# Regrouped DMA traffic of the sync engine in the attention phase: block round trip through DRAM scratch, value loads in quarters, order of the modulation load

A Trainium2 kernel in raw Bass, reviewed for correctness before it was run.

## The reference

~~~python
import numpy as np
import jax
import jax.numpy as jnp
def _softmax(x, axis=-1):
    return jax.nn.softmax(x, axis=axis)
def _gelu(x):
    return jax.nn.gelu(x, approximate=True)
def _silu(x):
    return jax.nn.silu(x)
def _sigmoid(x):
    return jax.nn.sigmoid(x)
def _layernorm(x, axis=-1, eps=1e-05):
    m = jnp.mean(x, axis=axis, keepdims=True)
    v = jnp.var(x, axis=axis, keepdims=True)
    return (x - m) / jnp.sqrt(v + eps)
def _scatter_add(tgt, idx, src, axis=0):
    return tgt.at[idx].add(src)
def _segment_sum(src, seg, n):
    return jax.ops.segment_sum(src, seg, n)
kernel_name = 'mk_cond_resid_d2_seqx_r2_b4e9fa'
def setup_inputs(seed: int=0):
    np.random.seed(seed)
    _w = jnp.asarray
    def _rec_inputs():
        import jax
        import jax.numpy as jnp
        _rk = jax.random.key(seed)
        x = -0.0002928 + 1 * jax.random.normal(jax.random.fold_in(_rk, 1), (8, 512, 512), jnp.float32)
        _lenS = 512 - jax.random.randint(jax.random.fold_in(_rk, 7), (8,), 0, max(1, 512 // 4) + 1, jnp.int32)
        _lenS2 = 512 - jax.random.randint(jax.random.fold_in(_rk, 8), (8,), 0, max(1, 512 // 4) + 1, jnp.int32)
        cond_256 = -0.106481 + 1.03144 * jax.random.normal(jax.random.fold_in(_rk, 12), (8, 128), jnp.float32)
        _validS = jnp.arange(512)[None, :] < _lenS[:, None]
        _validS2 = jnp.arange(512)[None, :] < _lenS2[:, None]
        _causal = jnp.tril(jnp.ones((512, 512), dtype=bool))
        mask_SxS_bk1 = jnp.broadcast_to(_validS[0:1, :], (512, 512))
        return (x, cond_256, mask_SxS_bk1)
    x, cond_256, mask_SxS_bk1 = _rec_inputs()
    def _L0_cond_setup():
        import jax, jax.numpy as jnp
        import numpy as np
        EPS = 1e-06
        key = jax.random.key(seed)
        ks = jax.random.split(key, 8)
        B, S, E, C = (2, 1024, 512, 128)
        x = jax.random.normal(ks[0], (B, S, E), dtype=jnp.float32)
        mask = jnp.triu(jnp.ones((S, S), dtype=bool), k=1)
        conditioning = jax.random.normal(ks[1], (B, C), dtype=jnp.float32)
        sc = 1.0 / np.sqrt(E)
        Wq = jax.random.normal(ks[2], (E, E), dtype=jnp.float32) * sc
        Wk = jax.random.normal(ks[3], (E, E), dtype=jnp.float32) * sc
        Wv = jax.random.normal(ks[4], (E, E), dtype=jnp.float32) * sc
        Wo = jax.random.normal(ks[5], (E, E), dtype=jnp.float32) * sc
        rms_scale = jnp.ones((E,), dtype=jnp.float32)
        Wc = jax.random.normal(ks[6], (2 * E, C), dtype=jnp.float32) * 0.02
        bc = jax.random.normal(ks[7], (2 * E,), dtype=jnp.float32) * 0.02
        return {'x': x, 'mask': mask, 'conditioning': conditioning, 'Wq': Wq, 'Wk': Wk, 'Wv': Wv, 'Wo': Wo, 'rms_scale': rms_scale, 'Wc': Wc, 'bc': bc}
    _L0_cond_all = _L0_cond_setup()
    _L0_cond_in = {k: v for k, v in _L0_cond_all.items() if k in ('Wq', 'Wk', 'Wv', 'Wo', 'rms_scale', 'Wc', 'bc')}
    del _L0_cond_all
    def _L1_cond_setup():
        import jax, jax.numpy as jnp
        import numpy as np
        EPS = 1e-08
        def hamilton(q1, q2):
            w1, x1, y1, z1 = (q1[..., i, :] for i in range(4))
            w2, x2, y2, z2 = (q2[..., i, :] for i in range(4))
            w = w1 * w2 - x1 * x2 - y1 * y2 - z1 * z2
            x = w1 * x2 + x1 * w2 + y1 * z2 - z1 * y2
            y = w1 * y2 - x1 * z2 + y1 * w2 + z1 * x2
            z = w1 * z2 + x1 * y2 - y1 * x2 + z1 * w2
            return jnp.stack([w, x, y, z], axis=-2)
        def _normalize(q):
            return q / jnp.sqrt(jnp.sum(q * q, axis=0, keepdims=True) + EPS)
        key = jax.random.key(seed)
        k1, k2, k3, k4 = jax.random.split(key, 4)
        B, T, d_model = (4, 2048, 512)
        quat_dim = d_model // 4
        x = jax.random.normal(k1, (B, T, d_model), dtype=jnp.float32)
        q_left = jax.random.normal(k2, (4, quat_dim), dtype=jnp.float32)
        q_right = jax.random.normal(k3, (4, quat_dim), dtype=jnp.float32)
        spectral_gate = jax.random.uniform(k4, (1, 1, 1, quat_dim), dtype=jnp.float32)
        return {'x': x, 'q_left': q_left, 'q_right': q_right, 'spectral_gate': spectral_gate}
    _L1_cond_all = _L1_cond_setup()
    _L1_cond_in = {k: v for k, v in _L1_cond_all.items() if k in ('q_right', 'spectral_gate')}
    del _L1_cond_all
    return {'x': x, 'cond_256': cond_256, 'mask_SxS_bk1': mask_SxS_bk1, 'L0_cond_Wq': _L0_cond_in['Wq'], 'L0_cond_Wk': _L0_cond_in['Wk'], 'L0_cond_Wv': _L0_cond_in['Wv'], 'L0_cond_Wo': _L0_cond_in['Wo'], 'L0_cond_rms_scale': _L0_cond_in['rms_scale'], 'L0_cond_Wc': _L0_cond_in['Wc'], 'L0_cond_bc': _L0_cond_in['bc'], 'L1_cond_q_right': _L1_cond_in['q_right'], 'L1_cond_spectral_gate': _L1_cond_in['spectral_gate']}
def reference(x, cond_256, mask_SxS_bk1, L0_cond_Wq, L0_cond_Wk, L0_cond_Wv, L0_cond_Wo, L0_cond_rms_scale, L0_cond_Wc, L0_cond_bc, L1_cond_q_right, L1_cond_spectral_gate):
    import jax
    import jax.numpy as jnp
    def _L0_cond_ref(x, mask, conditioning, Wq, Wk, Wv, Wo, rms_scale, Wc, bc):
        import jax, jax.numpy as jnp
        import numpy as np
        EPS = 1e-06
        B, S, E = x.shape
        H = 16
        D = E // H
        scale = D ** (-0.5)
        def proj(W):
            return (x @ W.T).reshape(B, S, H, D).transpose(0, 2, 1, 3)
        q, k, v = (proj(Wq), proj(Wk), proj(Wv))
        scores = jnp.einsum('bhsd,bhtd->bhst', q, k) * scale
        scores = jnp.where(mask[None, None, :, :], -jnp.inf, scores)
        attn = jax.nn.softmax(scores, axis=-1)
        out = jnp.einsum('bhst,bhtd->bhsd', attn, v)
        out = out.transpose(0, 2, 1, 3).reshape(B, S, E)
        out = out @ Wo.T
        rms = jnp.sqrt(jnp.mean(out * out, axis=-1, keepdims=True) + EPS)
        xn = out / rms * rms_scale
        mod = jax.nn.silu(conditioning) @ Wc.T + bc
        shift, sc = jnp.split(mod, 2, axis=-1)
        xn = xn * (1.0 + sc[:, None, :]) + shift[:, None, :]
        return xn
    def _L1_cond_ref(x, q_left, q_right, spectral_gate):
        import jax, jax.numpy as jnp
        import numpy as np
        EPS = 1e-08
        def hamilton(q1, q2):
            w1, x1, y1, z1 = (q1[..., i, :] for i in range(4))
            w2, x2, y2, z2 = (q2[..., i, :] for i in range(4))
            w = w1 * w2 - x1 * x2 - y1 * y2 - z1 * z2
            x = w1 * x2 + x1 * w2 + y1 * z2 - z1 * y2
            y = w1 * y2 - x1 * z2 + y1 * w2 + z1 * x2
            z = w1 * z2 + x1 * y2 - y1 * x2 + z1 * w2
            return jnp.stack([w, x, y, z], axis=-2)
        def _normalize(q):
            return q / jnp.sqrt(jnp.sum(q * q, axis=0, keepdims=True) + EPS)
        B, T, d_model = x.shape
        quat_dim = d_model // 4
        x_quat = x.reshape(B, T, 4, quat_dim)
        x_spectral = jnp.fft.fft(x_quat, axis=1)
        x_filtered = jnp.fft.ifft(x_spectral * spectral_gate, axis=1).real.astype(x.dtype)
        q_left_n = _normalize(q_left)
        q_right_n = _normalize(q_right)
        conj_sign = jnp.array([1.0, -1.0, -1.0, -1.0], dtype=x.dtype)[:, None]
        q_right_conj = q_right_n * conj_sign
        x_right = hamilton(x_filtered, q_right_conj)
        x_rotated = hamilton(q_left_n, x_right)
        return x_rotated.reshape(B, T, d_model)
    x = x + _L0_cond_ref(x, mask_SxS_bk1, cond_256, L0_cond_Wq, L0_cond_Wk, L0_cond_Wv, L0_cond_Wo, L0_cond_rms_scale, L0_cond_Wc, L0_cond_bc)
    x = x + _L1_cond_ref(x, cond_256, L1_cond_q_right, L1_cond_spectral_gate)
    return x
_drawn_inputs = setup_inputs
def setup_inputs(seed=0):
    import zlib
    import numpy as np
    out = dict(_drawn_inputs(seed))
    spreads = {'L0_cond_rms_scale': (1.0, 0.2)}
    factors = {'L0_cond_bc': 2.863}
    for name, (base, spread) in spreads.items():
        noise = np.random.default_rng([zlib.crc32(name.encode()), seed]).standard_normal(out[name].shape)
        drawn = base * np.exp(spread * noise) if base else spread * noise
        out[name] = jnp.asarray(drawn.astype(out[name].dtype))
    for name, factor in factors.items():
        out[name] = (out[name] * factor).astype(out[name].dtype)
    return out
~~~

## The kernel before

This version passed the check below.

Parts that the change does not touch are left out, as marked.

~~~python
from contextlib import ExitStack
import concourse.bass as bass
from concourse import mybir
ALU = mybir.AluOpType
ACT = mybir.ActivationFunctionType
AX_X = mybir.AxisListType.X
F32 = mybir.dt.float32
F32R = mybir.dt.float32r
BF16 = mybir.dt.bfloat16
U8 = mybir.dt.uint8
P = 128
B, S, E = 8, 512, 512
H, D = 16, 32
C = 128
KC = E // P
TC = S // P
HG = P // D
NG = H // HG
U = B * NG
TILES = TC * HG
N = U * TILES
RING, SLOTS = 10, HG + 1
EARLY = ((4, range(0, 3)), (5, range(3, 6)), (6, range(6, 9)))
EARLY_END = 9
SCORE_AHEAD, MASK_AHEAD, EXP_AHEAD = 7, 5, 2
SCORE_BANKS, TURN_BANKS = 3, 3
ALL, HALVES = tuple(range(TC)), ((0, 1), (2, 3))
GROUPS = [(u, ALL) for u in range(U - 2)] + [(u, half) for half in HALVES for u in (U - 2, U - 1)]
V = len(GROUPS)
BLOCK_PLACES = (1, 2, 4, 5)
BLOCKS_AT = (1, 2, 2, 3)
def tiles_of_group(chunks):
    tiles = [(i, c) for i in range(HG) for c in chunks]
    if chunks == ALL:
        blocked, tiles = tiles[:TC], tiles[TC:]
        for place, tile in zip(BLOCK_PLACES, blocked):
            tiles.insert(place, tile)
    return tiles
ORDER = [(v, u, i, c) for v, (u, chunks) in enumerate(GROUPS) for i, c in tiles_of_group(chunks)]
SIZE = [HG * len(chunks) for _, chunks in GROUPS]
FIRST = [sum(SIZE[:v]) for v in range(V + 1)]
KIND = ["early"] * NG + ["whole"] * (U - 2 - NG) + ["half"] * 4
GROUP_OF = {(u, c): v for v, (u, chunks) in enumerate(GROUPS) for c in chunks}
VALUES_AT = {'early': 2, 'whole': 2, 'half': 1}
SCALE_TURN_AT = {'early': 4, 'whole': 4, 'half': 1}
INVERT_AT = {'early': 1, 'whole': 1, 'half': 0}
SPREAD_AT = {"half": 1}
SCALE_OUT_AT = {'early': 4, 'whole': 4, 'half': 2}
NORM_AT = {'early': 6, 'whole': 6, 'half': 4}
HI_AT = {"half": 6}
LO_AT = {'half': 6}
SCORES = {'early': (1, 2, 1, 0, 1, 0, 0, 3, 1, 1, 1, 0, 2, 0, 2, 1), 'whole': (1, 2, 1, 0, 1, 0, 0, 3, 1, 1, 1, 0, 2, 0, 2, 1), 'half': (1,) * 8}
MASKS = {'early': (2, 3, 0, 0, 1, 1, 0, 2, 1, 2, 0, 1, 0, 1, 1, 1), 'whole': (2, 3, 0, 0, 1, 1, 0, 2, 1, 2, 0, 1, 0, 1, 1, 1), 'half': (0, 1, 2, 2, 1, 1, 1, 0)}
EXPS = {'early': (0, 6, 0, 1, 0, 0, 0, 2, 0, 2, 1, 0, 2, 0, 0, 2), 'whole': (0, 6, 0, 1, 0, 0, 0, 2, 0, 2, 1, 0, 2, 0, 0, 2), 'half': (0, 2, 1, 1, 1, 2, 0, 1)}
BY_ACT = {'early': '1--0--1011011011', 'whole': '1--0--1011011011', 'half': '01010011'}
BY_ACT = "".join(BY_ACT[kind] for kind in KIND)
TURNS = [n - BY_ACT[:n].count("-") for n in range(len(BY_ACT) + 1)]
PARTS_AT = (4, 4, 5, 5, 7, 7, 10, 13, 13, 15, 15, 15)
HELD_AT = {c: [(c, at) for at in PARTS_AT] for c in range(TC)}
HELD_OUT = {(c + 1, 1): c for c in range(TC)}
CHUNKS, LATE = TC * B - 3, (TC * B - 3, TC * B - 2, TC * B - 1)
POOL_GROUPS, LATE_X = V - 5, TC * (B - 1)
PROJECT_AT = {m: [(m + NG, at) for at in PARTS_AT] for m in range(CHUNKS - 3)}
# ... lines 64 to 67 left out
LATE_SHIFTS = {V - 4: (V - 4 - NG,), V - 3: (V - 3 - NG, LATE_X), V - 2: (LATE_X + 1, LATE_X + 2), V - 1: (LATE_X + 3,)}
SQUARE = {(m + NG + 1, 0 if KIND[m + NG + 1] == "whole" else 0): m for m in range(CHUNKS - 1)} | {(V - 1, 2): CHUNKS - 1}
RESCALE = {(m + NG + 1, 3 if KIND[m + NG + 1] == "whole" else 1): m for m in range(CHUNKS - 1)} | {(V - 1, 2): CHUNKS - 1}
WARM = 10
MASKED = 1e30
QSCALE = -float(D) ** -0.5
RMS_EPS, NORM_EPS = 1e-6, 1e-8
def f32(ap):
    return ap.bitcast(F32)
class Rows:
    def __init__(self, nc, ctx, scr):
        self.q = ctx.enter_context(nc.sbuf_tensor("q_rows", [P, 2, HG, S], F32R))
        self.k = ctx.enter_context(nc.sbuf_tensor("k_rows", [P, 2, HG, S], F32R))
        self.q_in = [ctx.enter_context(nc.semaphore(f"q_in{i}")) for i in range(2)]
        self.k_in = [ctx.enter_context(nc.semaphore(f"k_in{i}")) for i in range(2)]
        self.last_k_in = ctx.enter_context(nc.semaphore("last_k_in"))
        self.scr = scr
    def load_q(self, sp, u, r):
        sp.dma_start(f32(self.q[r::HG, u % 2]),
                     self.scr["q"][u, r % 2].rearrange("(i d) t -> d i t", d=D)).then_inc(self.q_in[u % 2], 16)
    def load_k(self, sp, u, r):
        sp.dma_start(f32(self.k_of(u)[r::HG]),
                     self.scr["k"][u, r // 2].rearrange("(i d) t -> d i t", d=D)).then_inc(
                         self.last_k_in if u == U - 1 else self.k_in[u % 2], 16)
    def k_of(self, u):
        return self.last_k if u == U - 1 else self.k[:, u % 2]
class Scores:
    def __init__(self, nc, ctx, rows, mask_bias, probs, score_ps):
        self.rows, self.mask_bias, self.probs, self.ps = rows, mask_bias, probs, score_ps
        self.den = ctx.enter_context(nc.sbuf_tensor("den", [P, 2, HG, TC], F32))
        self.least = ctx.enter_context(nc.sbuf_tensor("least", [P, 32], F32))
        self.scored, self.masked, self.exped, self.turned, self.blocked, self.inverted, self.spread, self.passed = [
            ctx.enter_context(nc.semaphore(n))
# ... lines 101 to 131 left out
class Kept:
    def __init__(self, nc, ctx):
        def sb(name, shape, dt):
            return ctx.enter_context(nc.sbuf_tensor(name, shape, dt))
        self.o_hi = sb("o_hi", [P, 2, NG, S], F32R)
        self.o_lo = sb("o_lo", [P, 2, NG, S], F32R)
        self.values = sb("v_sb", [P, 2, TC, E], F32R)
        self.mod = sb("mod_b", [P, 2, 2 * E], F32)
        self.v_in = [ctx.enter_context(nc.semaphore(f"v_in{i}")) for i in range(2)]
# ... lines 141 to 143 left out
def projections(nc, held, block, banks, xT, wT, scr, raw, setup, rows, scores, late, kept, done, wo_hi, wo_lo, mask,
                condT, cond, wcT, bc, rms_scale, q_right, gate, mod_scr, mask_bias, rot, ident):
    with ExitStack() as ctx:
        def sb(name, shape, dt):
            return ctx.enter_context(nc.sbuf_tensor(name, shape, dt))
        def sem(name):
            return held.enter_context(nc.semaphore(name))
# ... lines 151 to 200 left out
        VT, QKT = TC, 2 * NG
        TASKS = VT + QKT
        W_ORDER = (2, 0, 1, 3)
        LOADED = 16 * 8
        @block.sync
        def _(sp):
# ... lines 207 to 229 left out
            def store_v(b, c):
                sp.wait_ge(v_copied, VT * b + c + 1)
                sp.dma_start(scr["v"][b, c], v_out[:, c, :]).then_inc(v_stored[c], 16)
            def store_qk(b, which, g):
                sp.wait_ge(qk_lo_ready, QKT * b + NG * which + g + 1)
                to = scr["qk"[which]][b * NG + g]
                sp.dma_start(to[0], late[:, g, :]).then_inc(qk_stored[g], 16)
                sp.dma_start(to[1], late[:, 4 + g, :]).then_inc(qk_stored[g], 16)
            def batch(b, p, more, unit=None):
                for c in range(TC) if unit != 1 else ():
# ... lines 240 to 244 left out
                for which in range(2):
# ... lines 246 to 261 left out
                    if unit == 1 and which == 1:
                        for c in range(TC):
                            sp.wait_ge(v_stored[c], 16 * (B - 1))
                        sp.wait_ge(projected, TASKS * b + NG)
                        sp.dma_start(f32(kept.values[:, 0]), scr["v"][0].rearrange("c p e -> p c e")).then_inc(
                            kept.v_in[0], 16)
            batch(0, 0, True)
            batch(1, 1, True)
# ... lines 270 to 386 left out
        def _(pe):
# ... lines 388 to 392 left out
            def first_values():
# ... lines 394 to 403 left out
                for c in range(VT):
                    t = slice(c * P, (c + 1) * P)
                    pe.matmul(proj[:, c, :], x_hi[:, 0, KC - 1, t], w_hi[2][:, KC - 1, :], start=False, stop=False)
                    pe.matmul(proj[:, c, :], x_hi[:, 0, KC - 1, t], w_lo[2][:, KC - 1, :], start=False, stop=False)
# ... lines 408 to 417 left out
            def batch(b, p, first=False, last=False):
# ... lines 419 to 422 left out
                for c in range(VT) if not (first or last) else ():
                    pe.wait_ge(qk_lo_ready, QKT * b - 4 + c + 1)
                    t = slice(c * P, (c + 1) * P)
                    passes(proj[:, c, :], lambda k: x_hi[:, p, k, t], lambda k: x_lo[:, p, k, t],
                           lambda k: w_hi[2][:, k, :], lambda k: w_lo[2][:, k, :])
                for m in range(QKT):
# ... lines 429 to 435 left out
                    if first and m == NG:
                        pe.wait_ge(w_lo_ready, 1)
                    e = slice((m % NG) * P, (m % NG + 1) * P)
                    passes(proj[:, m % 4, :], lambda k: w_hi[w][:, k, e], lambda k: w_lo[w][:, k, e],
                           lambda k: x_hi[:, p, k, :], lambda k: x_lo[:, p, k, :], second=first and m == 0)
# ... lines 441 to 458 left out
        def _(pool):
# ... lines 460 to 501 left out
            for k in range(4):
                to = rot if k == 0 else term
                for j in range(4):
                    last = pool.tensor_tensor(to[:, j], left[:, k], right[:, k, j, :].unsqueeze(1).to_broadcast([P, 4, C]),
                                              ALU.mult)
                link(last)
                if k > 0:
                    link(pool.tensor_tensor(rot[:, :, :, :], rot[:, :, :, :], term[:, :, :, :], ALU.add))
            for i in range(4):
                last = pool.tensor_scalar(rot[:, i, i, :], rot[:, i, i, :], 1.0, 1.0, ALU.mult, ALU.add)
            last.then_inc(rot_ready, 1)
def attention(nc, held, block, banks, x, scr, rows, scores, late, late_x, kept, done, mod_scr, out, rot, ident, wo_hi,
              wo_lo):
    with ExitStack() as ctx:
        def sb(name, shape, dt=F32):
            return ctx.enter_context(nc.sbuf_tensor(name, shape, dt))
        def sem(name):
            return held.enter_context(nc.semaphore(name))
        probs, den = scores.probs, scores.den
        scored, masked, exped, turned, blocked = scores.scored, scores.masked, scores.exped, scores.turned, scores.blocked
        inverted, spread, passed = scores.inverted, scores.spread, scores.passed
        projected, qk_lo_ready, v_stored, qk_stored, mod_stored = done
        values_and_k = kept.values
        v_sb = f32(values_and_k[:, :, :, :])
        turned_probs = sb("turned_probs", [P, SLOTS, TC, S])
        blocks = sb("blocks", [P, TC, TC, TC, D])
        inv = sb("inv", [P, HG, TC])
        inv_d = sb("inv_d", [P, TC, HG, D])
        inv_T = sb("inv_T", [P, S])
        o_T = sb("o_T", [P, S])
        o_hi, o_lo, mod = kept.o_hi, kept.o_lo, kept.mod
        x_s = late[:, 4:6, :]
        junk = o_T[:, 0:E // 2].bitcast(BF16)
        sum_sq = sb("sum_sq", [P, 2])
        mean_sq = sb("mean_sq", [P, 2])
        rstd = sb("rstd", [P, 2])
        late_sum_sq = sb("late_sum_sq", [P, 3])
        late_rstd = sb("late_rstd", [P, 3])
        neg_half = sb("minus_half", [P, 1])
        mix, held_v = late[:, 0:4, :], late[:, 0, :]
        acc = late[:, 6:8, :]
        turn_ps, value_ps, y_ps = [banks[:, j, :] for j in (0, 1, 4)], banks[:, 2, :], banks[:, 3, :]
        late_ps = banks[:, 5:8, :]
        held_made, held_copied, held_stored = sem("held_made"), sem("held_copied"), sem("held_stored")
        v_in = kept.v_in
        mod_in = [sem(f"mod_in{i}") for i in range(2)]
        x_in = [sem(f"xc_in{i}") for i in range(2)]
        stored = [sem(f"stored{i}") for i in range(2)]
        out_act, out_dve = sem("out_act"), sem("out_dve")
        scale_turned, scale_out = sem("scale_turned"), sem("scale_out")
        valued, normed = sem("valued"), sem("normed")
        blocks_out = [sem(f"blocks_out{a}") for a in range(TC)]
        moved = sem("moved")
        o_hi_ready, o_ready = sem("o_hi_ready"), sem("o_ready")
        y_ready = sem("y_ready")
        squared = sem("squared")
        mean_ready, rstd_ready = sem("mean_ready"), sem("rstd_ready")
        scaled_ready = sem("scaled_ready")
        shifted = sem("shifted")
        summed = sem("summed")
        half_set = sem("half_set")
        mixing = sem("mixing")
        paired = sem("paired")
        rotated = sem("rotated")
        PLACES = []
        for n, (v, u, i, c) in enumerate(ORDER):
            if n == FIRST[v] + SCALE_TURN_AT[KIND[v]] and v > 0:
                PLACES.append(("scale", v - 1))
            if BY_ACT[n] != "-":
                PLACES.append(("tile", n))
        PLACES.append(("scale", V - 1))
        PLACE = {what: at for at, what in enumerate(PLACES)}
        def by_act(n):
            return BY_ACT[n] == "1"
        def outs(eng, n):
            return BY_ACT[:n + 1].count("1" if eng == "act" else "0")
        def turn_bank(what, n):
            return turn_ps[PLACE[what, n] % TURN_BANKS]
        def bank_free(pe, what, n):
            at = PLACE[what, n] - TURN_BANKS
            kind, n = PLACES[at] if at >= 0 else (None, 0)
            if kind == "scale":
                pe.wait_ge(scale_out, n + 1)
            elif kind == "tile" and by_act(n):
                pe.wait_ge(out_act, outs("act", n))
            elif kind == "tile":
                pe.wait_ge(out_dve, outs("dve", n))
        def span(chunks):
            return slice(chunks[0] * P, (chunks[-1] + 1) * P)
        def chunks_of(v):
            return GROUPS[v][1]
        def take_waits(eng):
            eng.sem_inc(passed, 1)
        def rotation_products(eng, to, chunk):
            return eng.tensor_tensor(to.rearrange("p j (i d) -> p j i d", i=4), rot[:, :, :, :],
                                     chunk.rearrange("p (j d) -> p j d", j=4).unsqueeze(2).to_broadcast([P, 4, 4, C]),
                                     ALU.mult)
        rows.last_k = values_and_k[:, 0]
        late_mix = [probs[:, 4 * j:4 * j + 4, :] for j in range(2)] + [blocks[:, :, :, :, :].rearrange(
            "p k j c t -> p k (j c t)")]
        late_junk = probs[:, RING - 1, 0:E // 2].bitcast(BF16)
        late_out = [turned_probs[:, 3, j, :] for j in range(3)]
        late_in = [sem(f"late_in{c}") for c in range(TC)]
        late_stored = [sem(f"late_stored{j}") for j in range(3)]
        late_squared, late_scaled, late_rstd_ready = sem("late_squared"), sem("late_scaled"), sem("late_rstd_ready")
        late_mean, late_summed, late_mixed = sem("late_mean"), sem("late_summed"), sem("late_mixed")
        late_paired, late_added, late_rotated = sem("late_paired"), sem("late_added"), sem("late_rotated")
        def x_of(m):
            return late_x[:, m % TC] if m >= LATE_X else x_s[:, m % 2]
        def y_of(m):
            return y_ps if m < CHUNKS else late_ps[:, m - CHUNKS, :]
        @block.sync
        def _(sp):
            def load_unit(u):
                if u >= 2:
                    sp.wait_ge(scored, TILES * (u - 1))
                for r in range(4):
                    rows.load_q(sp, u, r)
                    if u < U - 1:
                        rows.load_k(sp, u, r)
            def move_blocks(v):
                sp.wait_ge(blocked, TC * (v + 1))
                if v >= 2:
                    sp.wait_ge(moved, 16 * TC * (v - 1))
                for a in (0, 2, 1, 3):
                    sp.dma_start(scr["blocks"][v % 2, a].rearrange("(k p) t -> p k t", p=D),
                                 blocks[a * D:(a + 1) * D].rearrange("p k j c t -> p k (j c t)")).then_inc(blocks_out[a], 16)
                if v >= 2:
                    sp.wait_ge(valued, v - 1)
                for a in (0, 2, 1, 3):
                    sp.wait_ge(blocks_out[a], 16 * (v + 1))
                    sp.dma_start(turned_probs[:, HG * v % SLOTS, a, :], scr["blocks"][v % 2, a]).then_inc(moved, 16)
            def load_v(b):
                if b >= 2:
                    sp.wait_ge(valued, NG * (b - 1))
                if b == B - 1:
                    sp.wait_ge(held_stored, 16 * TC)
                sp.dma_start(v_sb[:, b % 2], scr["v"][b].rearrange("c p e -> p c e")).then_inc(v_in[b % 2], 16)
            def load_mod(b):
                if b >= 2:
                    sp.wait_ge(summed, TC * (b - 1))
                sp.dma_start(mod[:, b % 2], mod_scr[b].partition_broadcast(P)).then_inc(mod_in[b % 2], 16)
            def load_x(b, c):
                if TC * b + c >= 2:
                    sp.wait_ge(rotated, TC * b + c - 1)
                sp.dma_start(x_s[:, c % 2], x[b, c * P:(c + 1) * P, :]).then_inc(x_in[c % 2], 16)
            def store(m):
                b, c = m // TC, m % TC
                sp.wait_ge(rotated, m + 1)
                sp.dma_start(out[b, c * P:(c + 1) * P, :], acc[:, c % 2]).then_inc(stored[c % 2], 16)
            def store_held(c):
                sp.wait_ge(held_copied, c + 1)
                sp.dma_start(scr["v"][B - 1, c], held_v).then_inc(held_stored, 16)
            for j in range(4):
                sp.wait_ge(qk_stored[j], 16 * 4 * B)
            sp.wait_ge(mod_stored, 16)
            for v, (u, chunks) in enumerate(GROUPS):
                b, g = u // NG, u % NG
                if v == NG:
                    sp.wait_ge(held_made, TC)
                    load_v(1)
                    load_mod(0)
                if 1 <= v <= NG:
                    store_held(v - 1)
                if NG <= v < NG + LATE_X:
                    load_x(v // NG - 1, v % NG)
                if v >= NG + 2:
                    store(v - NG - 2)
                if chunks == ALL:
                    move_blocks(v)
                if u + 2 < U:
                    load_unit(u + 2)
                if v == V - 6:
                    sp.wait_ge(valued, NG * (B - 1))
                    for r in range(4):
                        rows.load_k(sp, U - 1, r)
                if g == 0 and b > 0:
                    load_mod(b)
                if g == 1 and 0 < b < B - 1:
                    load_v(b + 1)
                if v == V - 5:
                    for c in range(TC):
                        sp.dma_start(late_x[:, c], x[B - 1, c * P:(c + 1) * P, :]).then_inc(late_in[c], 16)
            store(CHUNKS - 1)
            for j, m in enumerate(LATE):
                sp.wait_ge(late_rotated, j + 1)
                sp.dma_start(out[m // TC, m % TC * P:(m % TC + 1) * P, :], late_out[j]).then_inc(late_stored[j], 16)
            for j in range(2):
                sp.wait_ge(stored[j], 16 * len(range(j, CHUNKS, 2)))
            for j in range(3):
                sp.wait_ge(late_stored[j], 16)
        @block.tensor
        def _(pe):
            def turn(n):
                pe.wait_ge(exped, n + 1)
                if PLACE["tile", n] < 2:
                    pe.wait_ge(qk_lo_ready, 2 * NG * B - 2 + PLACE["tile", n])
                bank_free(pe, "tile", n)
                for j in range(TC):
                    last = pe.transpose(turn_bank("tile", n)[:, j * P:(j + 1) * P], probs[:, n % RING, j * P:(j + 1) * P],
                                        ident[:, :])
                last.then_inc(turned, 1)
            def turn_scale(v):
                pe.wait_ge(spread, v + 1)
                bank_free(pe, "scale", v)
                for c in GROUPS[v][1]:
                    last = pe.transpose(turn_bank("scale", v)[:, c * P:(c + 1) * P],
                                        inv_d[:, c].rearrange("p i d -> p (i d)"), ident[:, :])
                last.then_inc(scale_turned, 1)
            def values(v, part):
                u, chunks = GROUPS[v]
                b, g, cols = u // NG, u % NG, span(chunks)
                if part == 0 and v % NG == 0:
                    pe.wait_ge(v_in[b % 2], 16 * (b // 2 + 1))
                if part == 0:
                    if v == 0:
                        pe.wait_ge(qk_lo_ready, 2 * NG * B)
                    pe.wait_ge(out_act, outs("act", FIRST[v + 1] - 1))
                    pe.wait_ge(out_dve, outs("dve", FIRST[v + 1] - 1))
                    if v > 0:
                        pe.wait_ge(normed if v <= POOL_GROUPS else o_ready, v)
                for i in range(HG):
                    h = HG * g + i
                    to, of = value_ps[i * D:(i + 1) * D, cols], turned_probs[:, (HG * u + i) % SLOTS, part, cols]
                    if i == 0 and chunks == ALL:
                        if part == 0:
                            pe.wait_ge(moved, 16 * TC * (v + 1))
                        to = to.rearrange("p (c a t) -> p a c t", c=TC, a=TC)
                        of = turned_probs[:, HG * u % SLOTS, :, part * P:(part + 1) * P].rearrange(
                            "p a (c t) -> p a c t", c=TC)
                    last = pe.matmul(to, v_sb[:, b % 2, part, h * D:(h + 1) * D], of,
                                     start=(part == 0), stop=(part == TC - 1))
                if part == TC - 1:
                    last.then_inc(valued, 1)
            def held_values(c, part):
                k, way = part // 3, part % 3
                if part == 0 and c == 0:
                    pe.wait_ge(qk_lo_ready, 2 * NG * B)
                if part == 0 and c > 0:
                    pe.wait_ge(held_copied, c)
                left = kept.x_lo if way == 2 else kept.x_hi
                right = kept.w_lo_v if way == 1 else kept.w_hi_v
                last = pe.matmul(y_ps, left[:, (B - 1) % 2, k, c * P:(c + 1) * P], right[:, k, :],
                                 start=(part == 0), stop=(part == 11))
                if part == 11:
                    last.then_inc(held_made, 1)
            def project(m, part):
                b, c = m // TC, m % TC
                k, way = part // 3, part % 3
                if way == 0:
                    pe.wait_ge(o_ready, GROUP_OF[NG * b + k, c] + 1)
                if part == 0 and m == 0:
                    pe.wait_ge(held_copied, TC)
                if part == 0 and 0 < m < CHUNKS:
                    pe.wait_ge(scaled_ready, m)
                if part == 0 and m >= CHUNKS:
                    pe.wait_ge(masked, N)
                t = slice(c * P, (c + 1) * P)
                left = o_lo if way == 2 else o_hi
                right = wo_lo if way == 1 else wo_hi
                last = pe.matmul(y_of(m), left[:, b % 2, k, t], right[:, k, :], start=(part == 0), stop=(part == 11))
                if part == 11:
                    last.then_inc(y_ready, 1)
            ahead = SCORE_AHEAD
            for n, (v, u, i, c) in enumerate(ORDER):
                t = n - FIRST[v]
                if t == VALUES_AT[KIND[v]] and v > 0:
                    for part in range(TC):
                        values(v - 1, part)
                if t == SCALE_TURN_AT[KIND[v]] and v > 0:
                    turn_scale(v - 1)
                for _ in range(SCORES[KIND[v]][t]):
                    if EARLY_END <= ahead < N:
                        scores.score(pe, ahead)
                    ahead += 1
                for held_c, places in HELD_AT.items():
                    for part, place in enumerate(places):
                        if place == (v, t):
                            held_values(held_c, part)
                for m, places in PROJECT_AT.items():
                    for part, (group, at) in enumerate(places):
                        if FIRST[group] + at == n:
                            project(m, part)
                if BY_ACT[n] != "-":
                    turn(n)
            for part in range(TC):
                values(V - 1, part)
            turn_scale(V - 1)
            for parts in (range(9), range(9, 12)):
                for m in LATE[1:]:
                    for part in parts:
                        project(m, part)
            for j in range(2):
                pe.wait_ge(late_mixed, j + 1)
                for k in range(4):
                    last = pe.matmul(turn_ps[j], ident[:, :], late_mix[j][:, k, :],
                                     start=(k == 0), stop=(k == 3))
                last.then_inc(late_added, 1)
        @block.vector
        def _(dve):
            def invert(v):
                dve.wait_ge(exped, FIRST[v + 1])
                chunks = slice(GROUPS[v][1][0], GROUPS[v][1][-1] + 1)
                if v > 0:
                    dve.wait_ge(spread, v)
                dve.reciprocal(inv[:, :, chunks], den[:, v % 2, :, chunks]).then_inc(inverted, 1)
            def block(n):
                v, u, i, c = ORDER[n]
                dve.wait_ge(exped, n + 1)
                if n == 0:
                    dve.wait_ge(projected, (TC + 2 * NG) * (B - 1) + 2 * NG)
                for a in range(TC) if c == 0 and v > 0 else ():
                    dve.wait_ge(blocks_out[a], 16 * v)
                dve.transpose(blocks[:, :, :, c, :].rearrange("p k j t -> p j k t"),
                              probs[:, n % RING, :].rearrange("p (j k t) -> p j k t", j=TC, k=TC)).then_inc(blocked, 1)
            def move_out(n):
                v, u, i, c = ORDER[n]
                h = HG * u + i
                dve.wait_ge(turned, TURNS[n + 1])
                if h >= SLOTS:
                    dve.wait_ge(valued, GROUP_OF[(h - SLOTS) // HG, c] + 1)
                dve.tensor_copy(turned_probs[:, h % SLOTS, :, c * P:(c + 1) * P],
                                turn_bank("tile", n).rearrange("p (j t) -> p j t", j=TC)).then_inc(out_dve, 1)
            def norm(v):
                cols = span(GROUPS[v][1])
                dve.wait_ge(valued, v + 1)
                dve.wait_ge(scale_out, v + 1)
                if v > 0:
                    dve.wait_ge(o_ready, v)
                to = o_T if v < POOL_GROUPS else value_ps
                if NG <= v < POOL_GROUPS:
                    dve.wait_ge(squared, v - NG + 1)
                dve.tensor_tensor(to[:, cols], value_ps[:, cols], inv_T[:, cols], ALU.mult).then_inc(normed, 1)
            def split_lo(v):
                u, chunks = GROUPS[v]
                b, g, cols = u // NG, u % NG, span(chunks)
                dve.wait_ge(o_hi_ready, v + 1)
                dve.tensor_tensor(o_lo[:, b % 2, g, cols], value_ps[:, cols], f32(o_hi[:, b % 2, g, cols]),
                                  ALU.subtract).then_inc(o_ready, 1)
            def held_out(c):
                dve.wait_ge(held_made, c + 1)
                if c > 0:
                    dve.wait_ge(held_stored, 16 * c)
                else:
                    dve.wait_ge(qk_stored[0], 16 * 4 * B)
                dve.tensor_copy(held_v, y_ps).then_inc(held_copied, 1)
            def rescale(m):
                b, c = m // TC, m % TC
                if m % TC == 0:
                    dve.wait_ge(mod_in[b % 2], 16 * (b // 2 + 1))
                dve.wait_ge(squared, m + 1)
                dve.wait_ge(rstd_ready, m + 1)
                if m >= 2:
                    dve.wait_ge(stored[c % 2], 16 * (m // 2))
                dve.scalar_tensor_tensor(acc[:, c % 2], y_of(m), rstd[:, c % 2:c % 2 + 1], mod[:, b % 2, E:],
                                         ALU.mult, ALU.mult).then_inc(scaled_ready, 1)
            def late_rescale(j):
                y = y_of(LATE[j])
# ... lines 860 to 915 left out
        def _(act):
            def move_out(n):
                v, u, i, c = ORDER[n]
                h = HG * u + i
                act.wait_ge(turned, TURNS[n + 1])
                if h >= SLOTS:
                    act.wait_ge(valued, GROUP_OF[(h - SLOTS) // HG, c] + 1)
                act.activation(turned_probs[:, h % SLOTS, :, c * P:(c + 1) * P],
                               turn_bank("tile", n).rearrange("p (j t) -> p j t", j=TC),
                               ACT.Copy).then_inc(out_act, 1)
            def spread_inverse(v):
                chunks = slice(GROUPS[v][1][0], GROUPS[v][1][-1] + 1)
                act.wait_ge(inverted, v + 1)
                act.wait_ge(scale_turned, v)
                act.activation(inv_d[:, chunks], inv[:, :, chunks].rearrange("p i c -> p c i").unsqueeze(3)
                               .to_broadcast([P, len(GROUPS[v][1]), HG, D]), ACT.Copy).then_inc(spread, 1)
            def move_scale(v):
                cols = span(GROUPS[v][1])
# ... lines 934 to 937 left out
            def split_hi(v):
                u, chunks = GROUPS[v]
                b, g, cols = u // NG, u % NG, span(chunks)
                act.wait_ge(normed, v + 1)
                act.activation(o_hi[:, b % 2, g, cols], value_ps[:, cols], ACT.Copy).then_inc(o_hi_ready, 1)
# ... lines 943 to 991 left out
        def _(pool):
            def spread_inverse(u):
# ... lines 994 to 996 left out
                pool.tensor_copy(inv_d[:, :, :, :], inv[:, :, :].rearrange("p i c -> p c i").unsqueeze(3)
                                 .to_broadcast([P, TC, HG, D])).then_inc(spread, 1)
            def split(u):
                b, g = u // NG, u % NG
# ... lines 1001 to 1028 left out
            def late_rms(j):
                to = late_rstd[:, j:j + 1]
                pool.wait_ge(late_squared, j + 1)
                pool.tensor_scalar(to, late_sum_sq[:, j:j + 1], 1.0 / E, RMS_EPS, ALU.mult, ALU.add).then_inc(late_mean, 1)
                pool.wait_ge(late_mean, j + 1)
                pool.tensor_tensor(to, to, neg_half[:, :], ALU.pow).then_inc(late_rstd_ready, 1)
            def add(m):
                pool.wait_ge(scaled_ready, m + 1)
# ... lines 1037 to 1073 left out
def program(nc, x, xT, cond, condT, mask, wT, rms_scale, wcT, bc, q_right, gate, out):
    scr = {n: nc.dram_tensor(f"{n}_scratch", (B * NG, 2, P, S), F32, kind="Internal").ap() for n in "qk"}
    scr["blocks"] = nc.dram_tensor("blocks_scratch", (2, TC, P, S), F32, kind="Internal").ap()
    scr["v"] = nc.dram_tensor("v_scratch", (B, TC, P, E), F32, kind="Internal").ap()
    mod_scr = nc.dram_tensor("mod_scratch", (B, 2 * E), F32, kind="Internal").ap()
    with ExitStack() as ctx:
        wo_hi = ctx.enter_context(nc.sbuf_tensor("wo_hi", [P, KC, E], F32R))
        wo_lo = ctx.enter_context(nc.sbuf_tensor("wo_lo", [P, KC, E], F32R))
        mask_bias = ctx.enter_context(nc.sbuf_tensor("mask_bias", [P, TC, S], BF16))
        rot = ctx.enter_context(nc.sbuf_tensor("rot", [P, 4, 4, C], F32))
        ident = ctx.enter_context(nc.sbuf_tensor("ident", [P, P], F32))
        with nc.sbuf_tensor("raw", [P, 4, KC, S], F32) as raw:
            pass
        with nc.sbuf_tensor("over_q_and_k", [P, 3, KC, S], F32), nc.sbuf_tensor("late_x", [P, TC, E], F32) as late_x:
            pass
        rows = Rows(nc, ctx, scr)
        late = ctx.enter_context(nc.sbuf_tensor("late", [P, 8, 512], F32))
        with nc.sbuf_tensor("setup", [P, RING * S], F32) as setup:
            pass
        probs = ctx.enter_context(nc.sbuf_tensor("probs", [P, RING, S], F32))
        banks = ctx.enter_context(nc.psum_tensor("banks", [P, 8, 512], F32))
        kept = Kept(nc, ctx)
        scores = Scores(nc, ctx, rows, mask_bias, probs, banks[:, 8 - SCORE_BANKS:8, :])
        projected, qk_lo_ready, mod_stored = [ctx.enter_context(nc.semaphore(n))
                                              for n in ("projected", "qk_lo_ready", "mod_stored")]
        v_stored = [ctx.enter_context(nc.semaphore(f"v_stored{i}")) for i in range(4)]
        qk_stored = [ctx.enter_context(nc.semaphore(f"qk_stored{i}")) for i in range(4)]
        done = projected, qk_lo_ready, v_stored, qk_stored, mod_stored
        block = ctx.enter_context(nc.Block())
        projections(nc, ctx, block, banks, xT, wT, scr, raw, setup, rows, scores, late, kept, done, wo_hi, wo_lo, mask,
                    condT, cond, wcT, bc, rms_scale, q_right, gate, mod_scr, mask_bias, rot, ident)
        attention(nc, ctx, block, banks, x, scr, rows, scores, late, late_x, kept, done, mod_scr, out, rot, ident, wo_hi,
                  wo_lo)
def kernel(**inputs):
# ... lines 1108 to 1130 left out
    dram = {n: nc.dram_tensor(f"in_{n}", a.shape, mybir.dt.from_np(a.dtype), kind="ExternalInput").ap()
            for n, a in arrays.items()}
    out = nc.dram_tensor("out_0", (B, S, E), F32, kind="ExternalOutput").ap()
# ... lines 1134 to 1139 left out
~~~

## The change

The DVE-transposed blocks now leave SBUF in four DMAs cut by column block k, each spanning all 128 partitions. They come back in two DMAs of two row blocks each, so the round trip takes six transfers per group instead of eight. The 1 MiB value load for each of batches 2 to 7 is cut into four chunk loads, so that it no longer sits as one lump in front of latency-critical moves. The first modulation load moves behind the block moves and unit loads of its iteration. The waits on `moved` and `v_in` are rescaled to match.

~~~diff
--- before.py
+++ after.py
@@ -549,9 +549,9 @@
         stored = [sem(f"stored{i}") for i in range(2)]
         out_act, out_dve = sem("out_act"), sem("out_dve")
         scale_turned, scale_out = sem("scale_turned"), sem("scale_out")
         valued, normed = sem("valued"), sem("normed")
-        blocks_out = [sem(f"blocks_out{a}") for a in range(TC)]
+        blocks_out = [sem(f"blocks_out{k}") for k in range(TC)]
         moved = sem("moved")
         o_hi_ready, o_ready = sem("o_hi_ready"), sem("o_ready")
         y_ready = sem("y_ready")
         squared = sem("squared")
@@ -621,23 +621,26 @@
                         rows.load_k(sp, u, r)
             def move_blocks(v):
                 sp.wait_ge(blocked, TC * (v + 1))
                 if v >= 2:
-                    sp.wait_ge(moved, 16 * TC * (v - 1))
-                for a in (0, 2, 1, 3):
-                    sp.dma_start(scr["blocks"][v % 2, a].rearrange("(k p) t -> p k t", p=D),
-                                 blocks[a * D:(a + 1) * D].rearrange("p k j c t -> p k (j c t)")).then_inc(blocks_out[a], 16)
+                    sp.wait_ge(moved, 32 * (v - 1))
+                to = scr["blocks"][v % 2].rearrange("a (k p) t -> a p k t", p=D)
+                for k in range(TC):
+                    sp.dma_start(to[:, :, k], blocks[:, k].rearrange("p j c t -> p (j c t)")).then_inc(blocks_out[k], 16)
                 if v >= 2:
                     sp.wait_ge(valued, v - 1)
-                for a in (0, 2, 1, 3):
-                    sp.wait_ge(blocks_out[a], 16 * (v + 1))
-                    sp.dma_start(turned_probs[:, HG * v % SLOTS, a, :], scr["blocks"][v % 2, a]).then_inc(moved, 16)
-            def load_v(b):
+                for k in range(TC):
+                    sp.wait_ge(blocks_out[k], 16 * (v + 1))
+                for a in range(0, TC, 2):
+                    sp.dma_start(turned_probs[:, HG * v % SLOTS, a:a + 2, :],
+                                 scr["blocks"][v % 2, a:a + 2].rearrange("a p t -> p a t")).then_inc(moved, 16)
+            def load_v(b, chunks):
                 if b >= 2:
                     sp.wait_ge(valued, NG * (b - 1))
                 if b == B - 1:
                     sp.wait_ge(held_stored, 16 * TC)
-                sp.dma_start(v_sb[:, b % 2], scr["v"][b].rearrange("c p e -> p c e")).then_inc(v_in[b % 2], 16)
+                sp.dma_start(v_sb[:, b % 2, chunks], scr["v"][b, chunks].rearrange("c p e -> p c e")).then_inc(
+                    v_in[b % 2], 16)
             def load_mod(b):
                 if b >= 2:
                     sp.wait_ge(summed, TC * (b - 1))
                 sp.dma_start(mod[:, b % 2], mod_scr[b].partition_broadcast(P)).then_inc(mod_in[b % 2], 16)
@@ -658,28 +661,31 @@
             for v, (u, chunks) in enumerate(GROUPS):
                 b, g = u // NG, u % NG
                 if v == NG:
                     sp.wait_ge(held_made, TC)
-                    load_v(1)
-                    load_mod(0)
+                    load_v(1, slice(0, TC))
                 if 1 <= v <= NG:
                     store_held(v - 1)
                 if NG <= v < NG + LATE_X:
                     load_x(v // NG - 1, v % NG)
                 if v >= NG + 2:
                     store(v - NG - 2)
+                if g == 0 and b >= 2:
+                    load_v(b, slice(TC - 1, TC))
                 if chunks == ALL:
                     move_blocks(v)
                 if u + 2 < U:
                     load_unit(u + 2)
                 if v == V - 6:
                     sp.wait_ge(valued, NG * (B - 1))
                     for r in range(4):
                         rows.load_k(sp, U - 1, r)
+                if v == NG:
+                    load_mod(0)
                 if g == 0 and b > 0:
                     load_mod(b)
-                if g == 1 and 0 < b < B - 1:
-                    load_v(b + 1)
+                if g > 0 and 0 < b < B - 1:
+                    load_v(b + 1, slice(g - 1, g))
                 if v == V - 5:
                     for c in range(TC):
                         sp.dma_start(late_x[:, c], x[B - 1, c * P:(c + 1) * P, :]).then_inc(late_in[c], 16)
             store(CHUNKS - 1)
@@ -711,9 +717,9 @@
             def values(v, part):
                 u, chunks = GROUPS[v]
                 b, g, cols = u // NG, u % NG, span(chunks)
                 if part == 0 and v % NG == 0:
-                    pe.wait_ge(v_in[b % 2], 16 * (b // 2 + 1))
+                    pe.wait_ge(v_in[b % 2], 16 + 64 * (b // 2))
                 if part == 0:
                     if v == 0:
                         pe.wait_ge(qk_lo_ready, 2 * NG * B)
                     pe.wait_ge(out_act, outs("act", FIRST[v + 1] - 1))
@@ -724,9 +730,9 @@
                     h = HG * g + i
                     to, of = value_ps[i * D:(i + 1) * D, cols], turned_probs[:, (HG * u + i) % SLOTS, part, cols]
                     if i == 0 and chunks == ALL:
                         if part == 0:
-                            pe.wait_ge(moved, 16 * TC * (v + 1))
+                            pe.wait_ge(moved, 32 * (v + 1))
                         to = to.rearrange("p (c a t) -> p a c t", c=TC, a=TC)
                         of = turned_probs[:, HG * u % SLOTS, :, part * P:(part + 1) * P].rearrange(
                             "p a (c t) -> p a c t", c=TC)
                     last = pe.matmul(to, v_sb[:, b % 2, part, h * D:(h + 1) * D], of,
@@ -809,10 +815,10 @@
                 v, u, i, c = ORDER[n]
                 dve.wait_ge(exped, n + 1)
                 if n == 0:
                     dve.wait_ge(projected, (TC + 2 * NG) * (B - 1) + 2 * NG)
-                for a in range(TC) if c == 0 and v > 0 else ():
-                    dve.wait_ge(blocks_out[a], 16 * v)
+                for k in range(TC) if c == 0 and v > 0 else ():
+                    dve.wait_ge(blocks_out[k], 16 * v)
                 dve.transpose(blocks[:, :, :, c, :].rearrange("p k j t -> p j k t"),
                               probs[:, n % RING, :].rearrange("p (j k t) -> p j k t", j=TC, k=TC)).then_inc(blocked, 1)
             def move_out(n):
                 v, u, i, c = ORDER[n]
~~~

## The check

The check is the build for the chip, then a run in the instruction-level simulator with its race detector on. The run must end, and the outputs must be finite and agree with the reference within bounds. The ways it can end:

A. it passes
B. a data race: two accesses to the same memory (SBUF, PSUM or DRAM) that nothing orders, a PSUM bank conflict among them
C. a semaphore race: a wait that different increments can meet, or an increment or clear that is not ordered with a wait and can change what the wait sees
D. deadlock or hang: instructions wait on each other for ever, whether the build finds the cycle, the simulator stops, or the run times out
E. NaN or inf turns up in an output or on the way
F. wrong values: finite, but they differ from the reference by more than the check allows
G. a read of memory that was never written or still holds another tile's data, or an access out of bounds
H. the build refuses the kernel: no space, an operand or instruction that the hardware rules do not allow, or a check of the builder such as low-precision accumulation
I. the chip stops the program with an error

## The review, before the run

**Block layout.** The old code stored `blocks[a*32+p, k, (j c t)]` at `scr[v%2, a][k*32+p]`. The new destination is `"a (k p) t -> a p k t"` indexed `[:, :, k]`, so source partition `a*32+p` of `blocks[:, k]` lands at row `k*32+p` of block `a`. The bytes end up in the same place. The four k-DMAs write disjoint rows, but those rows interleave, so their address spans overlap where the old ones were contiguous. An exact overlap test finds nothing.

**Shapes: the place of least trust.** The destination is [4, 32, 512] and the source is [128, 512]. Both hold 65,536 elements in the same flat order. The `a` and `p` strides in DRAM cannot merge (65,536 against 32·512), and splitting the SBUF partitions into two dims would mis-address. The source is therefore correctly left with partitions in dim 0. Every other visible DMA has equal shapes, so a builder that insists on equality would refuse this one. The Trainium skill's DMA page derives the engine count from each side's own slowest dim, which suggests that the sides may differ. Here that gives 4 engines, which is slower but still raises the full 16.

**`blocks_out`.** Each semaphore gets 16 per group. Every row block now depends on all four k stores, and the code waits for all four `blocks_out[k], 16 * (v + 1)` before either read-back. DVE waits for all four at `16 * v` before its c = 0 transpose overwrites `blocks`. One increment per semaphore is in flight at a time.

**`moved`.** Two DMAs give 32 per group. PE waits `32 * (v + 1)`. Scratch half `v % 2` is rewritten after `32 * (v - 1)`, which covers group v-2, its last reader. Neighbouring groups share this semaphore exactly as they did with 64 per group. Half groups (v ≥ 30) neither move blocks nor wait. A wait in unseen code still counting 64 per group would hang, but none is visible.

**`turned_probs`.** Slot `HG * v % SLOTS` last belonged to head 4v-5 of group v-2. `sp.wait_ge(valued, v - 1)` still precedes the read-back. The slices [128, 2, 512] match on both sides for a = 0 and 2.

**Value chunks.**
- Batch 0 is loaded whole in the projection phase and batch 1 whole at v = 4, 16 each.
- For batches 2 to 7, chunks 0, 1 and 2 are issued at g = 1, 2, 3 of the batch before, through `slice(g - 1, g)` under `0 < b < B - 1`.
- Chunk 3 is issued at g = 0 of the batch itself, under `b >= 2`. Since u = 28 occurs once, batch 7 gets it once. That is 64 per batch.
- The PE target `16 + 64 * (b // 2)` gives 16, 16, 80, 80, 144, 144, 208, 208, equal to the totals on each parity. The repeat at v = 32 asks for 208 again.
- Loads for b+2 wait for `valued` of all of batch b, so no later increment can meet an earlier wait, and the overwritten bytes have no reader left.
- Batch 7 still waits `held_stored, 16 * TC` before each chunk.
- `last_k` takes `values[:, 0]` at v = 28, after `valued` reaches 28. Batch 7 uses half 1.

**Deadlock.** Chunk 3 comes before `move_blocks(v)` in the same SP iteration, and PE already needed that move for `values(v)`. Its wait, `valued >= 4(b-1)`, is long met. At v = 4, `load_mod(0)` now follows `move_blocks(4)` and `load_unit(6)`, which need `blocked` 20, `moved` 96, `valued` 3 and `scored` 80. None of these depends on `rescale(0)` in group 5, the first visible consumer of `mod_in[0]`. It is still behind the `held_made` wait, so aliasing is no worse.

**Numerics and PSUM.** No arithmetic, bank or matmul flag changes.

Chances: A 70, B 6, C 4, D 5, E 1, F 2, G 1, H 10, I 1.

Forecast: A.

## The result

The version failed with a semaphore race.

~~~text
SemaphoreRace: SP (I-1790) increments semaphore 182:moved from 32 to 48 and is not ordered after PE (I-2752)'s wait for it >= 32, which can be met by SP (I-1768) (incremented it to 16), SP (I-1769) (incremented it to 32) and also by SP (I-1769) (incremented it to 32) and this update: on hardware the wait may pass after either.
~~~

## The repair

A later version passed the same check. Against the failing version:

~~~diff
--- before.py
+++ after.py
@@ -545,19 +545,19 @@
         held_made, held_copied, held_stored = sem("held_made"), sem("held_copied"), sem("held_stored")
         v_in = kept.v_in
         mod_in = [sem(f"mod_in{i}") for i in range(2)]
         x_in = [sem(f"xc_in{i}") for i in range(2)]
         stored = [sem(f"stored{i}") for i in range(2)]
         out_act, out_dve = sem("out_act"), sem("out_dve")
         scale_turned, scale_out = sem("scale_turned"), sem("scale_out")
         valued, normed = sem("valued"), sem("normed")
         blocks_out = [sem(f"blocks_out{k}") for k in range(TC)]
-        moved = sem("moved")
+        moved = [sem(f"moved{i}") for i in range(2)]
         o_hi_ready, o_ready = sem("o_hi_ready"), sem("o_ready")
         y_ready = sem("y_ready")
         squared = sem("squared")
         mean_ready, rstd_ready = sem("mean_ready"), sem("rstd_ready")
         scaled_ready = sem("scaled_ready")
         shifted = sem("shifted")
         summed = sem("summed")
         half_set = sem("half_set")
         mixing = sem("mixing")
@@ -616,29 +616,29 @@
                 if u >= 2:
                     sp.wait_ge(scored, TILES * (u - 1))
                 for r in range(4):
                     rows.load_q(sp, u, r)
                     if u < U - 1:
                         rows.load_k(sp, u, r)
             def move_blocks(v):
                 sp.wait_ge(blocked, TC * (v + 1))
                 if v >= 2:
-                    sp.wait_ge(moved, 32 * (v - 1))
+                    sp.wait_ge(moved[v % 2], 32 * (v // 2))
                 to = scr["blocks"][v % 2].rearrange("a (k p) t -> a p k t", p=D)
                 for k in range(TC):
                     sp.dma_start(to[:, :, k], blocks[:, k].rearrange("p j c t -> p (j c t)")).then_inc(blocks_out[k], 16)
                 if v >= 2:
                     sp.wait_ge(valued, v - 1)
                 for k in range(TC):
                     sp.wait_ge(blocks_out[k], 16 * (v + 1))
                 for a in range(0, TC, 2):
                     sp.dma_start(turned_probs[:, HG * v % SLOTS, a:a + 2, :],
-                                 scr["blocks"][v % 2, a:a + 2].rearrange("a p t -> p a t")).then_inc(moved, 16)
+                                 scr["blocks"][v % 2, a:a + 2].rearrange("a p t -> p a t")).then_inc(moved[v % 2], 16)
             def load_v(b, chunks):
                 if b >= 2:
                     sp.wait_ge(valued, NG * (b - 1))
                 if b == B - 1:
                     sp.wait_ge(held_stored, 16 * TC)
                 sp.dma_start(v_sb[:, b % 2, chunks], scr["v"][b, chunks].rearrange("c p e -> p c e")).then_inc(
                     v_in[b % 2], 16)
             def load_mod(b):
                 if b >= 2:
@@ -725,19 +725,19 @@
                     pe.wait_ge(out_act, outs("act", FIRST[v + 1] - 1))
                     pe.wait_ge(out_dve, outs("dve", FIRST[v + 1] - 1))
                     if v > 0:
                         pe.wait_ge(normed if v <= POOL_GROUPS else o_ready, v)
                 for i in range(HG):
                     h = HG * g + i
                     to, of = value_ps[i * D:(i + 1) * D, cols], turned_probs[:, (HG * u + i) % SLOTS, part, cols]
                     if i == 0 and chunks == ALL:
                         if part == 0:
-                            pe.wait_ge(moved, 32 * (v + 1))
+                            pe.wait_ge(moved[v % 2], 32 * (v // 2 + 1))
                         to = to.rearrange("p (c a t) -> p a c t", c=TC, a=TC)
                         of = turned_probs[:, HG * u % SLOTS, :, part * P:(part + 1) * P].rearrange(
                             "p a (c t) -> p a c t", c=TC)
                     last = pe.matmul(to, v_sb[:, b % 2, part, h * D:(h + 1) * D], of,
                                      start=(part == 0), stop=(part == TC - 1))
                 if part == TC - 1:
                     last.then_inc(valued, 1)
             def held_values(c, part):
                 k, way = part // 3, part % 3
~~~

## Why

**The fault.** All groups that move blocks share one semaphore, `moved`. Each group's two read-backs raise it by 16 each with `.then_inc(moved, 16)`. PE waits for a running total: `pe.wait_ge(moved, 32 * (v + 1))`.

**Which instructions.** `>= 32` on PE is `values(0, 0)`. The updates to 16 and 32 are group 0's two read-backs. After I-1769 the SP code runs:

- `load_unit(2)`: one wait and eight DMAs, 1770 to 1778
- `store_held(0)`: a wait and a DMA, 1779 and 1780
- the wait on `blocked`, 1781
- four stores, 1782 to 1785
- four waits on `blocks_out`, 1786 to 1789

So I-1790 is group 1's first read-back, which fits its update from 32 to 48.

**Nothing orders it after PE's wait.** In `move_blocks(1)` both waits under `if v >= 2:` are skipped. In general `sp.wait_ge(valued, v - 1)` covers `values` up to group v-2 only, and `32 * (v - 1)` counts read-backs up to group v-2. Neither places group v's updates behind PE's wait for group v-1. The message counts whole DMAs: 32 can be I-1768 and I-1769, or I-1769 and I-1790. On a chip the increments come engine by engine, so 32 can be reached with part of I-1790's in it while some engines still owe theirs for I-1768 or I-1769.

**Why the earlier version passed.** It shared `moved` in the same way, and the visible waits on `moved` and `valued` differ only in scale. The likely difference is the shape of the stores. The Trainium skill's "DMA: Bandwidth & Descriptors" says that a DMA uses the largest k ≤ 16 dividing both sides' slowest dims. It adds that an engine's semaphore write lands only after that engine's earlier writes.

The old stores were [32, 4, 512] on both sides, so k = 16. Waiting for group 1's store then showed that group 0's read-backs had landed on all 16 engines. The new stores pair [4, 32, 512] with [128, 512], so k = 4, and the other 12 engines may still owe their increments. On this account the wait for the stores drained `moved` by accident before, and no longer does.

**The repair.** It makes `moved` a pair indexed by `v % 2`, and all its changed lines serve that.

- Group v+2, the next user of group v's semaphore, first waits on it for 32 * (v // 2 + 1), which is the code's `32 * (v // 2)` with v+2 put in for v, so every earlier increment on it has landed.
- Before its read-backs it also waits `valued, v - 1`, which for group v+2 means `valued >= v + 1`. PE raises that at the end of `values(v)`, after its wait on `moved[v % 2]`.

Each PE wait can thus be met only by its own group's two DMAs and earlier completed ones. This cures the race and does not merely silence the check.

**Kept by the repair.** The stores' new layout, the four `blocks_out[k]` waits, the `load_v` quarters with `16 + 64 * (b // 2)`, and the moved `load_mod(0)` are all unchanged in the passing version. The unequal shapes were accepted by the build.

**Not settled.** Whether the checker follows engine sharing, and whether the instruction carries the patterns as written, is not shown. Much of DVE's and ACT's loop is left out, so the absence of a path through `blocked` rests on the message. The old stores with two read-backs per group, or the new stores with four, were not run.

## On a chip

It could do harm. The same skill page reports, as measured on trn2, that two DMAs in flight on one semaphore can let a wait pass with data still stale; here the code would let `values(0)` multiply part of `turned_probs` slot 0 before it landed, giving wrong numbers without an error. Whether the real timing would reach that window is not shown.

## The review in hindsight

The step that went wrong is "Neighbouring groups share this semaphore exactly as they did with 64 per group." It took the old version's pass as proof that sharing was safe, without asking what kept group v's increments from meeting PE's wait for group v-1.

A trip through `move_blocks(1)` would have raised the question. With v = 1 there is no wait on `moved` or `valued`, so, unless `blocked` orders it, which the message rules out, the third read-back can be issued while PE still waits for 32 and can supply part of that total. The review checked that group v-2 was covered and that totals matched. It did not check the neighbour v-1.

The clue was also in hand: "Here that gives 4 engines, which is slower but still raises the full 16." That treated the engine count as a matter of speed. Comparing it with the old [32, 4, 512] stores, which by the same rule use 16 engines, would have shown that a completed store no longer implies that earlier read-backs had landed on the other 12.

The review put its least trust in the unequal shapes, and the build accepted them. Its test for `v_in`, that "no later increment can meet an earlier wait", was the right one and was not applied to `moved`.

## What to carry to other kernels

When DMAs of successive trips raise one semaphore, matching totals are not enough: for each wait, find the next trip's first increment and the line that orders it after the wait or after the increments that the wait counts, starting with early trips whose guards are skipped. If an increment can be issued while the wait is still open and before the counted ones are known to have landed, one cure is to give each in-flight slot its own semaphore; ask the same question again at each reuse of a slot. When a DMA's shape changes, recompute how many engines it uses, since its completion says nothing about earlier transfers on engines it does not touch.
